# A change to a kernel

A Trainium2 kernel in raw Bass. Each change is traced through the code before it is run; then its result is given, and at the end why.

## The inputs

From the reference program:

~~~python
kernel_name = 'mk_adj_resnorm_d4_adj_r2_a3f381'
~~~

The reference program's inputs, by name, type and shape:

~~~text
x: float32 [16, 512, 128]
adj: float32 [512, 512]
L0_gnn_Wc: float32 [128, 128]
L0_gnn_bc: float32 [128]
L0_gnn_g1: float32 [128]
L0_gnn_be1: float32 [128]
L0_gnn_Wq: float32 [128, 128]
L0_gnn_Wk: float32 [128, 128]
L0_gnn_Wv: float32 [128, 128]
L0_gnn_Wo: float32 [128, 128]
L0_gnn_bo: float32 [128]
L0_gnn_g2: float32 [128]
L0_gnn_be2: float32 [128]
L0_gnn_W1: float32 [128, 256]
L0_gnn_b1: float32 [256]
L0_gnn_W2: float32 [256, 128]
L0_gnn_b2: float32 [128]
L0_gnn_g3: float32 [128]
L0_gnn_be3: float32 [128]
L1_gnn_Wg0: float32 [128, 128]
L1_gnn_bg0: float32 [128]
L1_gnn_Wg1: float32 [128, 128]
L1_gnn_bg1: float32 [128]
L1_gnn_Wih: float32 [4, 512, 128]
L1_gnn_Whh: float32 [4, 512, 128]
L1_gnn_bih: float32 [4, 512]
L1_gnn_bhh: float32 [4, 512]
L2_gnn_W1: float32 [256, 128]
L2_gnn_b1: float32 [256]
L2_gnn_g1: float32 [256]
L2_gnn_be1: float32 [256]
L2_gnn_W2: float32 [128, 256]
L2_gnn_b2: float32 [128]
L2_gnn_g2: float32 [128]
L2_gnn_be2: float32 [128]
L3_gnn_W: float32 [3, 128, 128]
L3_gnn_bias: float32 [128]
~~~

## The kernel

This version passes the check below. Parts that the changes do not touch are left out, as marked.

~~~python
from contextlib import ExitStack
import concourse.bass as bass
from concourse import mybir
ALU = mybir.AluOpType
ACT = mybir.ActivationFunctionType
AX = mybir.AxisListType
F32 = mybir.dt.float32
F32R = mybir.dt.float32r
P = 128
FULL = 4
FAST = 8
SQUARINGS = FULL + FAST + 1
MATVECS = 2
# ... lines 14 to 17 left out
def batch(b, d):
    return b[0], b[1] + d
def at(b, uses=1, use=0):
    i, off = b
    value = off * uses + use + 1
    return value if i is None else i * (2 * uses) + value
def program(nc, a, out):
    x_dram = a["x"]
    NB, N, D = x_dram.shape
    NT = N // P
    HEADS = 4
    HD = D // HEADS
# ... lines 30 to 33 left out
    LN_A = 3
# ... lines 35 to 37 left out
        nb = max(n for n in (1, 2, 4) if n * w <= 512)
# ... lines 39 to 52 left out
    with ExitStack() as ctx:
        def sb(name, shape, dtype=F32):
            return ctx.enter_context(nc.sbuf_tensor(name, shape, dtype))
        def sem(name):
            return ctx.enter_context(nc.semaphore(name))
        bank = [ctx.enter_context(nc.psum_tensor(f"bank{n}", [P, 512], F32)) for n in range(8)]
        X = sb("X", [P, NB * N])
        H = sb("H", [P, NB * N])
        adjT = sb("adjT", [P, NT, N])
        maskb = sb("maskb", [P, NT, N])
# ... lines 63 to 82 left out
        cols = sb("cols", [P, ncol])
        lbias = sb("lbias", [P, SKIPS * 4])
        token_bias = ["L0_gnn_bc", "L1_gnn_bg0", "L1_gnn_bg1"]
        biasB = sb("biasB", [P, len(token_bias), D])
# ... lines 87 to 107 stand in the diff
        def tiles(n, w=D):
            return arena[:, n, 0:NT * w].rearrange("p (t d) -> p t d", t=NT)
# ... lines 110 to 113 left out
        WhhR = H[:, 2048:4096].rearrange("p (k h) -> p k h", h=P)
        V1R = H[:, 4096:4096 + 2 * P].rearrange("p (k h) -> p k h", h=P)
        V2R = H[:, 4608:4608 + 2 * P]
        vecs = H[:, 5120:5120 + P]
# ... lines 118 to 150 stand in the diff
        dgT = arena[:, 8, :].rearrange("p (t d) -> p t d", t=NT)
        eF = [arena[:, 9 + p, :] for p in range(2)]
        bnF = [arena[:, 11 + p, :] for p in range(2)]
        enT, e2F = tiles(13), arena[:, 16, :]
        e3F = [arena[:, 14 + p, :] for p in range(2)]
        hk = arena[:, 17:20, :].rearrange("p a b -> p (a b)").rearrange("p (t c) -> p t c", t=NT)
        eoT = [tiles(20 + p) for p in range(2)]
        names = """adj_loaded weights_loaded rows_loaded pool_step ident_ready ones_ready adj_turned adjT_ready
            weights_turned weights_ready cols_turned cols_ready bias_spread bias_ready mat_ready trace_part
# ... lines 160 to 168 stand in the diff
            ahat_step ahat_ready c_z c_z_turned c_stats c_aggr c_var c_rstd c_normed c_turned c_x2 c_agg c_agF c_lin c_bn_stats
            bn1_var bn1_rstd bn1_ready d_mid d_hr d_lin d_stat d_out bn2_ready split_ready
# ... lines 171 to 176 stand in the diff
                return t[:, off * N:(off + 1) * N]
            return t[:, bass.ds(i * (2 * N) + off * N, N)]
        def hold(eng, name, value):
            eng.wait_ge(s[name], value)
# ... lines 181 to 199 stand in the diff
                step((None, b), b % 2, [n <= b for n in range(stages)], b)
            with eng.Fori(peel // 2, PAIRS) as i:
# ... lines 202 to 264 left out
        def _(pe):
            mm, tr = nc.tensor.matmul, nc.tensor.transpose
            def turn(dst, src):
                for t in range(NT):
                    ins = tr(dst[:, t * P:(t + 1) * P], src(t), ident[:])
                return ins
# ... lines 271 to 283 left out
            turn(bank[4], lambda t: V1R[:, t, :] if t < 2 else V2R[:, (t - 2) * P:(t - 1) * P]).then_inc(s["weights_turned"], 1)
# ... lines 285 to 291 left out
            mm(bank[4][:, 0:1], ones[:], small[:, 4:5], start=True, stop=True).then_inc(s["trace_spread"], 1)
            def square(i, n, src):
                pe.wait_ge(s["square_act"], i * 4 + halves_written(n))
                pe.wait_ge(s["square_dve"], i * 4 + halves_written(n))
                for m in range(NT):
# ... lines 297 to 299 left out
                    if m == 0:
                        pe.wait_ge(s["trace_part"], i * 2 + (n + 2))
                        mm(bank[4][:, 0:1], ones[:], small[:, 4:5], start=True, stop=True).then_inc(s["trace_spread"], 1)
# ... lines 303 to 309 left out
            for n in range(MATVECS + 1):
                pe.wait_ge(s["vec_ready"], n + 1)
                src = Ba if n < MATVECS else Msym
                for m in range(NT):
                    for k in range(NT):
                        ins = mm(bank[5][:, m:m + 1], src[:, k, m * P:(m + 1) * P], y0[:, k:k + 1],
                                 start=k == 0, stop=k == NT - 1)
# ... lines 317 to 419 stand in the diff
            with pe.Fori(0, SLABS // 2) as i:
                for n, (k, c, nb, w, t, last) in enumerate(steps):
# ... lines 422 to 440 left out
            mm(bank[0][:, :], ones[:], diag, start=True, stop=True).then_inc(s["diag_spread"], 1)
            pe.wait_ge(s["ahat_ready"], 1)
            def step(b, p, on, first):
                nb, lb = batch(b, -1), batch(b, -2)
                if on[0]:
# ... lines 446 to 448 left out
                    turn(bank[p], lambda t: cF[p][:, t * P:(t + 1) * P]).then_inc(s["c_z_turned"], 1)
# ... lines 450 to 479 left out
            def step(b, p, on, first):
# ... lines 481 to 491 left out
                if on[3]:
# ... lines 493 to 495 left out
                    for t in reversed(range(NT)):
                        mm(o[:, 0:(t + 1) * P], hk[:, t, D:2 * D], upT[:, t, 0:(t + 1) * P], start=t == NT - 1, stop=False,
                           skip_group_check=True)
                    for t in range(NT):
                        mm(o[:, t * P:(t + 1) * P], hk[:, t, 0:D], dgT[:, t, :], start=False, stop=False, skip_group_check=True)
                    for t in reversed(range(NT)):
                        ins = mm(o[:, t * P:N], hk[:, t, 2 * D:3 * D], loT[:, t, t * P:N], start=False, stop=t == 0,
                                 skip_group_check=True)
# ... lines 504 to 512 left out
        def _(act):
            go = nc.scalar.activation
# ... lines 515 to 517 left out
            go(cols[:], bank[5][:, 0:ncol], ACT.Copy).then_inc(s["cols_ready"], 1)
            act.wait_ge(s["bias_spread"], 1)
            go(biasB[:, :, :].rearrange("p a d -> p (a d)"), bank[6][:, 0:3 * D], ACT.Copy).then_inc(s["bias_ready"], 1)
# ... lines 521 to 528 left out
            def square(i, n, dst):
                act.wait_ge(s["scale_ready"], i * 2 + (n + 1))
                for m in (0, 2):
                    act.wait_ge(s["squared"], i * 8 + (4 * n + m + 1))
                    go(dst[:, m, :], bank[m][:, :], ACT.Copy, scale=small[:, 8:9]).then_inc(s["square_act"], 1)
# ... lines 534 to 537 left out
            for m in (0, 2):
                go(Ra[:, m, :], Ba[:, m, :], ACT.Copy).then_inc(s["square_act"], 1)
            with act.Fori(0, FAST // 2) as i:
# ... lines 541 to 594 stand in the diff
                    for p in range(2):
                        act.wait_ge(s["hs_ready"], nth(i, p, NS, n - 1, HS))
                        for g in gates[n]:
                            act.wait_ge(s[f"gates_done{p}"], i * NG + (number[n, g] + 1))
                            go(G[p][:, g, 0:nb * w], bank[4 * p + g][:, 0:nb * w], ACT.Tanh if g == 2 else ACT.Sigmoid,
                               bias=lbias[:, (k - 1) * 4 + g:(k - 1) * 4 + g + 1]).then_inc(s[f"acts_ready{p}"], 1)
                    for p in range(2):
                        act.wait_ge(s["c_ready"], nth(i, p, NS, n))
                        go(G[p][:, 2, 0:nb * w], cell[p][:, 0:nb * w], ACT.Tanh).then_inc(s["tc_ready"], 1)
            def step(b, p, on, first):
                nb = batch(b, -1)
                if on[1]:
                    hold(act, "c_turned", at(nb))
                    go(of_batch(X, nb), bank[2][:, :], ACT.Copy).then_inc(s["c_x2"], 1)
                    hold(act, "c_agg", at(nb))
                    go(of_batch(H, nb), bank[3][:, :], ACT.Copy).then_inc(s["c_agF"], 1)
# ... lines 611 to 623 left out
            def step(b, p, on, first):
                b2 = batch(b, -2)
                if on[2]:
                    act.wait_ge(s["n1_turned"], at(b2))
                    go(e3F[p], bank[1][:, :], ACT.Copy).then_inc(s["e_x3"], 1)
                if on[0]:
                    if first >= 2:
                        hold(act, "e_z", at(b2))
                    go(bnF[p], of_batch(H, b), ACT.Identity, scale=affine2[:, 0:1], bias=affine2[:, 1:2]).then_inc(s["e_bn"], 1)
                if on[2]:
                    act.wait_ge(s["e_lin"], at(b2))
                    for t in (2, 3):
                        ins = go(hk[:, t, :], bank[2 + t][:, 0:3 * D], ACT.Copy)
                    ins.then_inc(s["e_hk_b"], 1)
            run_pipe(act, step, 5)
        @block.vector
        def _(dve):
# ... lines 641 to 646 left out
            def ccol(name, c=0):
                return cols[:, col[name] + c:col[name] + c + 1]
            links = [0]
            def link(ins):
                links[0] += 1
                ins.then_inc(s["prep_dve"], 1)
                dve.wait_ge(s["prep_dve"], links[0])
# ... lines 654 to 699 left out
            v.tensor_reduce(y0, Ba, AX.X, ALU.add).then_inc(s["vec_ready"], 1)
# ... lines 701 to 708 left out
            v.tensor_reduce(small[:, 16:17], small[:, 20:24], AX.X, ALU.add).then_inc(s["dots_ready"], 1)
# ... lines 710 to 724 left out
            link(v.tensor_tensor(small[:, 48:52], small[:, 36:40], small[:, 40:44], ALU.add))
            link(v.scalar_tensor_tensor(out=small[:, 52:56], in0=small[:, 48:52], scalar=1.0, in1=small[:, 44:48], op0=ALU.add, op1=ALU.subtract))
            dve.wait_ge(s["vec_done"], MATVECS + 1)
# ... lines 728 to 734 stand in the diff
            v.sem_inc(s["d_out"], 2)
            v.sem_inc(s["out_stored0"], 16)
            v.sem_inc(s["out_stored1"], 16)
            dve.wait_ge(s["lam_ready"], 1)
            dve.wait_ge(s["bias_ready"], 1)
            def norm(src, dst, q):
# ... lines 741 to 824 stand in the diff
            with dve.Fori(0, SLABS // 2) as i:
                late = 0
                for n, (k, c, nb, w, t, last) in enumerate(steps):
                    cw = slice(0, nb * w)
                    for p in range(2):
                        if t == 0:
                            dve.wait_ge(s[f"acts_ready{p}"], i * NG + (number[n, 2] + 1))
                            v.tensor_tensor(cell[p][:, cw], G[p][:, 0, cw], G[p][:, 2, cw], ALU.mult).then_inc(s["c_ready"], 1)
                        else:
# ... lines 834 to 836 left out
                            v.tensor_tensor(G[p][:, 0, cw], G[p][:, 0, cw], G[p][:, 2, cw], ALU.mult).then_inc(s["parts_ready"], 1)
                            dve.wait_ge(s["parts_ready"], nth(i, p, NSL, late))
                            v.tensor_tensor(cell[p][:, cw], G[p][:, 0, cw], G[p][:, 1, cw], ALU.add).then_inc(s["c_ready"], 1)
                    for p in range(2):
# ... lines 841 to 848 left out
                        v.tensor_tensor(dst, g3, tc, ALU.mult).then_inc(s["hs_ready"], 1)
# ... lines 850 to 876 left out
            def step(b, p, on, first):
                lb = batch(b, -2)
                if on[0]:
                    dve.wait_ge(s["c_z_turned"], at(b))
                    stats(token_tiles(bank[p]), p, "c_stats", "c_aggr", at(b))
                    dve.wait_ge(s["c_rstd"], at(b))
                    norm(token_tiles(bank[p]), cnT[p], p).then_inc(s["c_normed"], 1)
                if on[2]:
                    hold(dve, "c_lin", at(lb))
                    for c in range(2):
                        q, off = lb
                        place = slice(off * 6, off * 6 + 6) if q is None else bass.ds(q * 12 + off * 6, 6)
                        ins = v.bn_stats(stats1[:, c, place], bank[4 + 2 * p + c][:, :])
                    ins.then_inc(s["c_bn_stats"], 1)
# ... lines 891 to 912 left out
            def step(b, p, on, first):
# ... lines 914 to 920 left out
                if on[4]:
                    q, off = b4
                    v_stored = 16 + 16 * (off // 2)
                    dve.wait_ge(s[f"out_stored{p}"], v_stored if q is None else q * 16 + v_stored)
# ... lines 925 to 929 left out
                if on[3]:
                    dve.wait_ge(s["e_out"], at(b3))
                    v.scalar_tensor_tensor(out=e2F, in0=bank[6][:, :], scalar=ccol("L3_gnn_bias"), in1=e3F[1 - p],
                                           op0=ALU.add, op1=ALU.add).then_inc(s["e_z2"], 1)
# ... lines 934 to 940 left out
        def _(pool):
# ... lines 942 to 949 left out
            def rsqrt(q, wait, value, mid, done):
                hold(pool, wait, value)
# ... lines 952 to 969 stand in the diff
            def step(b, p, on, first):
                if on[0]:
                    if first >= 2:
                        hold(pool, "c_z_turned", at(batch(b, -2)))
                    g.tensor_tensor(cF[p], of_batch(H, b), of_batch(X, b), ALU.add).then_inc(s["c_z"], 1)
                    rsqrt(p, "c_aggr", at(b), "c_var", "c_rstd")
            run_pipe(pool, step, 3)
            for n in range(3):
                pool.wait_ge(s["bn1_var"], n + 1)
                g.tensor_scalar(small[:, 2:3], small[:, 1:2], EPS, None, ALU.add).then_inc(s["pool_step"], 1)
# ... lines 980 to 990 left out
            def step(b, p, on, first):
                if on[0]:
                    if first >= 2:
                        hold(pool, "e_z_turned", at(batch(b, -2)))
                    hold(pool, "e_bn", at(b))
                    g.tensor_tensor(eF[p], bnF[p], of_batch(X, b), ALU.add).then_inc(s["e_z"], 1)
                if on[4]:
                    rsqrt(1, "n2_aggr", at(batch(b, -4)), "n2_var", "n2_rstd")
                if on[1]:
                    rsqrt(0, "n1_aggr", at(batch(b, -1)), "n1_var", "n1_rstd")
# ... lines 1001 to 1015 left out
~~~

## The check

Each version is built for the chip and then run in the instruction-level simulator with its race detector on. The run must end, and the outputs must be finite and agree with the reference within bounds. A version can fail by a data race, a semaphore race, a deadlock, NaN or inf, wrong values, a read of memory that it has not written, or a refusal by the build. The simulator fills memory that was never written with NaN and refuses most reads of bytes that still belong to an earlier tile.

## Change 1, to the kernel above

~~~diff
--- before.py
+++ after.py
@@ -87,21 +87,22 @@
         lam2 = sb("lam2", [P, 1])
         affine1 = sb("affine1", [P, 2, 2])
         affine2 = sb("affine2", [P, 2])
-        stats1 = sb("stats1", [P, 2, NB * 6])
         q_high, q_low, k_high, k_low = (sb(n, [P, N], F32R) for n in ("q_high", "q_low", "k_high", "k_low"))
         Qs = [sb(f"Qs{p}", [P, HEADS, N], F32R) for p in range(2)]
         Ks = [sb(f"Ks{p}", [P, HEADS, N], F32R) for p in range(2)]
         Ra, Rb = Qs
-        stats2 = sb("stats2", [P, NB * 6])
         st = [sb(f"st{p}", [P, NT, 6]) for p in range(2)]
         mv = [sb(f"mv{p}", [P, NT, 2]) for p in range(2)]
         vpe = [sb(f"vpe{p}", [P, NT]) for p in range(2)]
         rstd = [sb(f"rstd{p}", [P, NT]) for p in range(2)]
         negmax = [sb(f"negmax{p}", [P, NT * HEADS]) for p in range(2)]
         rinv = [sb(f"rinv{p}", [P, HEADS]) for p in range(2)]
-        vA = [sb(f"vA{p}", [P, NT, HEADS, HD + 1]) for p in range(2)]
+        VW = HD + 2
+        vA = [sb(f"vA{p}", [P, NT, HEADS, 2, VW], F32R) for p in range(2)]
+        pT_high = [sb(f"pT_high{n}", [P, 512], F32R) for n in range(2)]
+        pT_low = sb("pT_low", [P, 512], F32R)
         small = sb("small", [P, 64])
-        NSLOT = 32
+        NSLOT = 30
         arena = sb("arena", [P, NSLOT, 512])
         def slot(n, k=1):
             return arena[:, n:n + k, :]
@@ -118,33 +119,36 @@
         rows = H[:, 5632:6656]
         junk = H[:, 6656:7168]
         y0 = H[:, 7168:7172]
-        WihT = slot(24, 4).rearrange("p a (b h) -> p (a b) h", h=P)
-        WhhT = slot(28, 4).rearrange("p a (b h) -> p (a b) h", h=P)
+        WihT = slot(22, 4).rearrange("p a (b h) -> p (a b) h", h=P)
+        WhhT = slot(26, 4).rearrange("p a (b h) -> p (a b) h", h=P)
         xT = [tiles(n) for n in range(2)]
         xpF, reluF = arena[:, 2, :], arena[:, 2, :]
         yT, ynT = tiles(3), tiles(4)
         x1F = arena[:, 5, :]
-        RING = 2
-        prob = [arena[:, 6 + n, :] for n in range(RING)]
-        probT = [arena[:, 8 + n, :] for n in range(RING)]
-        oT = [tiles(12 + n) for n in range(2)]
-        oF = arena[:, 14, :]
-        zF, znT = arena[:, 15, :], tiles(16)
-        x2F, hid, x3F, xaF = arena[:, 17, :], slot(18, 2), arena[:, 20, :], arena[:, 21, :]
-        uT, h1F = tiles(22), arena[:, 23, :]
+        prob = [arena[:, 6 + n, :] for n in range(2)]
+        oT = [tiles(8 + n) for n in range(2)]
+        oF = arena[:, 10, :]
+        zF, znT = arena[:, 11, :], tiles(12)
+        x2F, hid, x3F, xaF = arena[:, 13, :], slot(14, 2), arena[:, 16, :], arena[:, 17, :]
+        uT, h1F = tiles(18), arena[:, 19, :]
         tasks = [(t, h) for t in range(NT) for h in range(HEADS)]
         TASKS = len(tasks)
-        SLOTS = TASKS + 2
-        SB = 3
+        BEFORE, AFTER, GRAPH = -18, TASKS + 3, 2 * TASKS + 11
+        score_bank = [n % 3 for n in range(TASKS - 1)] + [1]
         OB, AB0, AB1, MB, GB = 3, 4, 5, 6, 7
-        def o_region(h):
-            c = h * (HD + 1)
-            return slice(c, c + HD + 1)
+        def bank_user(n):
+            for d in range(1, TASKS):
+                if score_bank[(n - d) % TASKS] == score_bank[n]:
+                    return (n - d) % TASKS, int(n < d)
+        def o_region(h, width):
+            return slice(h * 2 * VW, h * 2 * VW + width)
         G = [slot(6 * p, 4) for p in range(2)]
         cell, hst = ([arena[:, 6 * p + 4 + n, :] for p in range(2)] for n in range(2))
         diag = arena[:, NSLOT - 1, :]
         cF = [arena[:, 9 + p, :] for p in range(2)]
         cnT = [tiles(11 + p) for p in range(2)]
+        stats1 = arena[:, 20, 0:2 * NB * 6].rearrange("p (c n) -> p c n", c=2)
+        stats2 = arena[:, 21, 0:NB * 6]
         hr = [slot(13 + 2 * p, 2) for p in range(2)]
         upT = slot(0, 4)
         loT = slot(4, 4)
@@ -160,9 +164,9 @@
             trace_spread squared scale_ready square_dve square_act vec_ready vec_done dots_ready dots_spread
             lam_ready prep_dve mask_ready hold_sem inv_trace diag_ready diag_spread
             x_loaded0 x_loaded1 x_turned agg_done xF_ready xp_ready tok_done y_ready a_stats a_aggr a_var a_rstd
-            a_normed a_turned relu_ready x1_ready x1_kept q_done k_done v_done q_high_ready k_high_ready v_ready
-            split_done stacked0 stacked1 scores_done max_ready probs_ready probs_turned probT_ready pv_done
-            rinv_ready o_ready o_turned oF_ready wo_done z_ready z_turned mlp_done g_ready w2_done
+            a_normed a_turned relu_ready x1_ready x1_kept q_done k_done v_done q_high_ready k_high_ready v_high_ready v_ready
+            split_done stacked0 stacked1 scores_done max_ready probs_ready probs_turned pT_high_ready pT_low_ready pv_done
+            o_high_ready o_sum_ready o_ready o_turned oF_ready wo_done z_ready z_turned mlp_done g_ready w2_done
             gnn_tok u_ready gnn_agg h1_ready h_done
             stats_ready aggr_ready var_ready rstd_ready ln_normed ln_turned ln_out
             gates_done0 gates_done1 acts_ready0 acts_ready1 parts_ready c_ready tc_ready hs_ready
@@ -171,6 +175,8 @@
             e_bn e_z e_z_turned n1_stats n1_aggr n1_var n1_rstd n1_normed n1_turned e_x3 e_lin e_hk_a e_hk_b e_out
             e_z2 e_z2_turned n2_stats n2_aggr n2_var n2_rstd n2_normed out_stored0 out_stored1"""
         s = {n: sem(n) for n in names.split()}
+        def v_part(p, part):
+            return vA[p][:, :, :, part, 0:HD].rearrange("p t h d -> p (t h) d")
         def of_batch(t, b):
             i, off = b
             if i is None:
@@ -181,19 +187,21 @@
             eng.sem_inc(s["hold_sem"], 1)
         def halves_written(n):
             return 2 * n + 2 + (2 if n >= FULL else 0)
+        def due(b, j, sigma):
+            k, slot_of = divmod(sigma, TASKS)
+            i, off = b
+            n = off - k if i is None else 4 + off - k
+            if slot_of != j or (i is None and not 0 <= n < NB):
+                return None
+            return batch(b, -k), n % 2, n
         def run_steps(eng, step):
-            step((None, -1), 1, False, True, False, False, -1)
-            step((None, 0), 0, True, True, False, False, 0)
-            step((None, 1), 1, True, True, True, False, 1)
-            step((None, 2), 0, True, True, True, True, 2)
-            step((None, 3), 1, True, True, True, True, 3)
+            for b in range(-2, 4):
+                step((None, b))
             with eng.Fori(2, PAIRS - 1) as i:
                 for p in range(2):
-                    step((i, p), p, True, True, True, True, 3)
-            step((None, NB - 2), 0, True, True, True, True, 3)
-            step((None, NB - 1), 1, True, False, True, True, 3)
-            step((None, NB), 0, False, False, True, True, 3)
-            step((None, NB + 1), 1, False, False, False, True, 3)
+                    step((i, p))
+            for b in range(NB - 2, NB + 3):
+                step((None, b))
         def run_pipe(eng, step, stages):
             peel = 4
             for b in range(peel):
@@ -317,103 +325,110 @@
                 ins.then_inc(s["vec_done"], 1)
             pe.wait_ge(s["dots_ready"], 1)
             mm(bank[4][:, 0:2], ones[:], small[:, 16:18], start=True, stop=True).then_inc(s["dots_spread"], 1)
-            def step(b, p, att, before, after, graph, first=0):
-                nb, ab, gb = batch(b, 1), batch(b, -1), batch(b, -2)
-                for j in range(SLOTS):
-                    if att and j < TASKS:
+            def step(b):
+                for j in range(TASKS):
+                    if d := due(b, j, j):
+                        x, p, seen = d
                         t, h = tasks[j]
                         if j == 0:
-                            q, off = b
+                            q, off = x
                             v = 32 * 16 * (off // 2 + 1)
                             pe.wait_ge(s[f"stacked{p}"], v if q is None else q * (32 * 16) + v)
-                            if first > 0:
-                                pe.wait_ge(s["probT_ready"], at(ab, TASKS, TASKS - 1))
-                        if j >= SB:
-                            pe.wait_ge(s["probT_ready"], at(b, TASKS, j - SB))
-                        mm(bank[j % SB][:, :], Qs[p][:, h, t * P:(t + 1) * P], Ks[p][:, h, :], start=True, stop=True) \
+                        user, back = bank_user(j)
+                        if back <= seen:
+                            pe.wait_ge(s["pT_low_ready"], at(batch(x, -back), TASKS, user))
+                        mm(bank[score_bank[j]][:, :], Qs[p][:, h, t * P:(t + 1) * P], Ks[p][:, h, :], start=True, stop=True) \
                             .then_inc(s["scores_done"], 1)
-                    if before and j == 0:
-                        q, off = nb
-                        pe.wait_ge(s[f"x_loaded{1 - p}"], 16 * (off // 2 + 1) if q is None else q * 16 + 16 * (off // 2 + 1))
-                        if first > -1:
-                            pe.wait_ge(s["v_ready"], at(b))
-                            pe.wait_ge(s["split_done"], at(b))
-                        turn(bank[AB0], lambda t: xT[1 - p][:, t, :]).then_inc(s["x_turned"], 1)
+                    if d := due(b, j, BEFORE):
+                        x, p, seen = d
+                        q, off = x
+                        pe.wait_ge(s[f"x_loaded{p}"], 16 * (off // 2 + 1) if q is None else q * 16 + 16 * (off // 2 + 1))
+                        if seen >= 1:
+                            pe.wait_ge(s["v_ready"], at(batch(x, -1)))
+                            pe.wait_ge(s["split_done"], at(batch(x, -1)))
+                        turn(bank[AB0], lambda t: xT[p][:, t, :]).then_inc(s["x_turned"], 1)
                         for t in range(NT):
-                            ins = mm(bank[AB1][:, :], xT[1 - p][:, t, :], adjT[:, t, :], start=t == 0, stop=t == NT - 1)
+                            ins = mm(bank[AB1][:, :], xT[p][:, t, :], adjT[:, t, :], start=t == 0, stop=t == NT - 1)
                         ins.then_inc(s["agg_done"], 1)
-                    if before and j == 2:
-                        pe.wait_ge(s["xp_ready"], at(nb))
+                    if d := due(b, j, BEFORE + 2):
+                        pe.wait_ge(s["xp_ready"], at(d[0]))
                         for t in range(NT):
                             ins = mm(bank[AB0][:, t * D:(t + 1) * D], xpF[:, t * P:(t + 1) * P], W["Wc"][:], start=True, stop=True)
                         ins.then_inc(s["tok_done"], 1)
-                    if before and j == 4:
-                        pe.wait_ge(s["a_normed"], at(nb))
+                    if d := due(b, j, BEFORE + 5):
+                        pe.wait_ge(s["a_normed"], at(d[0]))
                         turn(bank[AB1], lambda t: ynT[:, t, :]).then_inc(s["a_turned"], 1)
-                    if before and j == 6:
-                        pe.wait_ge(s["x1_ready"], at(nb))
+                    if d := due(b, j, BEFORE + 7):
+                        pe.wait_ge(s["x1_ready"], at(d[0]))
                         mm(bank[AB0][:, :], W["Wq"][:], x1F, start=True, stop=True).then_inc(s["q_done"], 1)
                         mm(bank[AB1][:, :], W["Wk"][:], x1F, start=True, stop=True).then_inc(s["k_done"], 1)
-                    if before and j == 8:
-                        pe.wait_ge(s["split_done"], at(nb))
+                    if d := due(b, j, BEFORE + 9):
+                        pe.wait_ge(s["split_done"], at(d[0]))
                         for t in range(NT):
                             ins = mm(bank[AB0][:, t * D:(t + 1) * D], x1F[:, t * P:(t + 1) * P], W["Wv"][:], start=True, stop=True)
                         ins.then_inc(s["v_done"], 1)
-                    if after and j == 0:
-                        pe.wait_ge(s["o_ready"], at(ab, NT, NT - 1))
-                        if first > 1:
-                            pe.wait_ge(s["ln_out"], at(gb, LN_A, 2))
-                        turn(bank[MB], lambda t: oT[1 - p][:, t, :]).then_inc(s["o_turned"], 1)
-                    if after and j == 1:
-                        pe.wait_ge(s["oF_ready"], at(ab))
+                    if d := due(b, j, AFTER):
+                        x, p, seen = d
+                        pe.wait_ge(s["o_ready"], at(x, NT, NT - 1))
+                        if seen >= 1:
+                            pe.wait_ge(s["ln_out"], at(batch(x, -1), LN_A, 2))
+                        turn(bank[MB], lambda t: oT[p][:, t, :]).then_inc(s["o_turned"], 1)
+                    if d := due(b, j, AFTER + 1):
+                        pe.wait_ge(s["oF_ready"], at(d[0]))
                         mm(bank[MB][:, :], W["Wo"][:], oF, start=True, stop=True).then_inc(s["wo_done"], 1)
                     for use, slot_z, slot_n in ((0, 3, 5), (1, 9, 11), (2, 13, 15)):
-                        if after and j == slot_z:
-                            pe.wait_ge(s["z_ready"], at(ab, LN_A, use))
+                        if d := due(b, j, AFTER + slot_z):
+                            pe.wait_ge(s["z_ready"], at(d[0], LN_A, use))
                             turn(bank[MB], lambda t: zF[:, t * P:(t + 1) * P]).then_inc(s["z_turned"], 1)
-                        if after and j == slot_n:
-                            pe.wait_ge(s["ln_normed"], at(ab, LN_A, use))
+                        if d := due(b, j, AFTER + slot_n):
+                            pe.wait_ge(s["ln_normed"], at(d[0], LN_A, use))
                             turn(bank[MB], lambda t: znT[:, t, :]).then_inc(s["ln_turned"], 1)
-                    if after and j == 6:
-                        pe.wait_ge(s["ln_out"], at(ab, LN_A, 0))
-                        if first > 2:
-                            pe.wait_ge(s["h_done"], at(batch(b, -3)))
+                    if d := due(b, j, AFTER + 6):
+                        x, p, seen = d
+                        pe.wait_ge(s["ln_out"], at(x, LN_A, 0))
+                        if seen >= 2:
+                            pe.wait_ge(s["h_done"], at(batch(x, -2)))
                         mm(bank[MB][:, :], W1[:, 0:P], x2F, start=True, stop=True)
                         mm(bank[GB][:, :], W1[:, P:2 * P], x2F, start=True, stop=True).then_inc(s["mlp_done"], 1)
-                    if after and j == 8:
-                        pe.wait_ge(s["g_ready"], at(ab))
+                    if d := due(b, j, AFTER + 8):
+                        pe.wait_ge(s["g_ready"], at(d[0]))
                         for c in range(2):
                             ins = mm(bank[MB][:, :], W2[:, c, :], hid[:, c, :], start=c == 0, stop=c == 1)
                         ins.then_inc(s["w2_done"], 1)
-                    for v, slot_u, slot_g, src, w in ((0, 8, 10, xaF, "Wg0"), (1, 12, 14, h1F, "Wg1")):
-                        if graph and j == slot_u:
+                    for v, src, w in ((0, xaF, "Wg0"), (1, h1F, "Wg1")):
+                        if d := due(b, j, GRAPH + 4 * v):
                             if v == 0:
-                                pe.wait_ge(s["ln_out"], at(gb, LN_A, 2))
+                                pe.wait_ge(s["ln_out"], at(d[0], LN_A, 2))
                             else:
-                                pe.wait_ge(s["h1_ready"], at(gb))
+                                pe.wait_ge(s["h1_ready"], at(d[0]))
                             for t in range(NT):
                                 ins = mm(bank[GB][:, t * D:(t + 1) * D], src[:, t * P:(t + 1) * P], W[w][:], start=True, stop=True)
                             ins.then_inc(s["gnn_tok"], 1)
-                        if graph and j == slot_g:
-                            pe.wait_ge(s["u_ready"], at(gb, 2, v))
+                        if d := due(b, j, GRAPH + 4 * v + 2):
+                            pe.wait_ge(s["u_ready"], at(d[0], 2, v))
                             for t in range(NT):
                                 ins = mm(bank[GB][:, :], uT[:, t, :], adjT[:, t, :], start=t == 0, stop=t == NT - 1)
                             ins.then_inc(s["gnn_agg"], 1)
-                    n = j - 1
-                    if att and 0 <= n < TASKS:
-                        pe.wait_ge(s["probs_ready"], at(b, TASKS, n))
-                        turn(bank[n % SB], lambda m: prob[n % RING][:, m * P:(m + 1) * P]).then_inc(s["probs_turned"], 1)
-                    n = j - 2
-                    if att and 0 <= n < TASKS:
+                    n = (j - 1) % TASKS
+                    if d := due(b, j, n + 1):
+                        pe.wait_ge(s["probs_ready"], at(d[0], TASKS, n))
+                        turn(bank[score_bank[n]], lambda m: prob[n % 2][:, m * P:(m + 1) * P]).then_inc(s["probs_turned"], 1)
+                    n = (j - 2) % TASKS
+                    if d := due(b, j, n + 2):
+                        x, p, seen = d
                         t, h = tasks[n]
-                        pe.wait_ge(s["probT_ready"], at(b, TASKS, n))
                         if h == 0 and t > 0:
-                            pe.wait_ge(s["o_ready"], at(b, NT, t - 1))
-                        elif h == 0 and first > 0:
-                            pe.wait_ge(s["o_ready"], at(ab, NT, NT - 1))
+                            pe.wait_ge(s["o_ready"], at(x, NT, t - 1))
+                        elif h == 0 and seen >= 1:
+                            pe.wait_ge(s["o_ready"], at(batch(x, -1), NT, NT - 1))
+                        pe.wait_ge(s["pT_high_ready"], at(x, TASKS, n))
                         for m in range(NT):
-                            ins = mm(bank[OB][:, o_region(h)], probT[n % RING][:, m * P:(m + 1) * P], vA[p][:, m, h, :],
-                                     start=m == 0, stop=m == NT - 1)
+                            mm(bank[OB][:, o_region(h, 2 * VW)], pT_high[n % 2][:, m * P:(m + 1) * P],
+                               vA[p][:, m, h, :, :].rearrange("p a d -> p (a d)"), start=m == 0, stop=False, skip_group_check=True)
+                        pe.wait_ge(s["pT_low_ready"], at(x, TASKS, n))
+                        for m in range(NT):
+                            ins = mm(bank[OB][:, o_region(h, VW)], pT_low[:, m * P:(m + 1) * P], vA[p][:, m, h, 0, :],
+                                     start=False, stop=m == NT - 1, skip_group_check=True)
                         ins.then_inc(s["pv_done"], 1)
             run_steps(pe, step)
             pe.wait_ge(s["h_done"], NB)
@@ -541,54 +556,53 @@
                 square(i, FULL, Rb)
                 square(i, FULL + 1, Ra)
             square(0, FULL + FAST, Ba)
-            def step(b, p, att, before, after, graph, first=0):
-                nb, ab, gb = batch(b, 1), batch(b, -1), batch(b, -2)
-                for j in range(SLOTS):
-                    if att and j < TASKS:
-                        act.wait_ge(s["max_ready"], at(b, TASKS, j))
-                        go(prob[j % RING], prob[j % RING], ACT.Exp, bias=negmax[p][:, j:j + 1], scale=-1.0).then_inc(s["probs_ready"], 1)
-                    if before and j == 0:
-                        hold(act, "x_turned", at(nb))
-                        go(of_batch(X, nb), bank[AB0][:, :], ACT.Copy).then_inc(s["xF_ready"], 1)
-                    if before and j == 4:
-                        act.wait_ge(s["a_turned"], at(nb))
+            def step(b):
+                for j in range(TASKS):
+                    if d := due(b, j, j):
+                        x, p, seen = d
+                        act.wait_ge(s["max_ready"], at(x, TASKS, j))
+                        go(prob[j % 2], prob[j % 2], ACT.Exp, bias=negmax[p][:, j:j + 1], scale=-1.0).then_inc(s["probs_ready"], 1)
+                    if d := due(b, j, BEFORE):
+                        hold(act, "x_turned", at(d[0]))
+                        go(of_batch(X, d[0]), bank[AB0][:, :], ACT.Copy).then_inc(s["xF_ready"], 1)
+                    if d := due(b, j, BEFORE + 5):
+                        act.wait_ge(s["a_turned"], at(d[0]))
                         go(reluF, bank[AB1][:, :], ACT.Relu, scale=c1("L0_gnn_g1"), bias=c1("L0_gnn_be1")).then_inc(s["relu_ready"], 1)
-                    if before and j == 6:
-                        act.wait_ge(s["q_done"], at(nb))
+                    if d := due(b, j, BEFORE + 7):
+                        act.wait_ge(s["q_done"], at(d[0]))
                         go(q_high[:], bank[AB0][:, :], ACT.Copy, scale=-float(HD) ** -0.5).then_inc(s["q_high_ready"], 1)
-                        act.wait_ge(s["k_done"], at(nb))
+                        act.wait_ge(s["k_done"], at(d[0]))
                         go(k_high[:], bank[AB1][:, :], ACT.Copy).then_inc(s["k_high_ready"], 1)
-                    if before and j == 8:
-                        act.wait_ge(s["v_done"], at(nb))
-                        go(vA[1 - p][:, :, :, 0:HD].rearrange("p t h d -> p (t h) d"),
-                           bank[AB0][:, :].rearrange("p (k d) -> p k d", d=HD), ACT.Copy).then_inc(s["v_ready"], 1)
-                    if after and j == 0:
-                        act.wait_ge(s["o_turned"], at(ab))
+                    if d := due(b, j, BEFORE + 9):
+                        act.wait_ge(s["v_done"], at(d[0]))
+                        go(v_part(d[1], 0), bank[AB0][:, :].rearrange("p (k d) -> p k d", d=HD), ACT.Copy).then_inc(s["v_high_ready"], 1)
+                    if d := due(b, j, AFTER):
+                        act.wait_ge(s["o_turned"], at(d[0]))
                         go(oF, bank[MB][:, :], ACT.Copy).then_inc(s["oF_ready"], 1)
-                    if after and j == 5:
-                        act.wait_ge(s["ln_turned"], at(ab, LN_A, 0))
+                    if d := due(b, j, AFTER + 5):
+                        act.wait_ge(s["ln_turned"], at(d[0], LN_A, 0))
                         go(x2F, bank[MB][:, :], ACT.Identity, scale=c1("L0_gnn_g2"), bias=c1("L0_gnn_be2")).then_inc(s["ln_out"], 1)
-                    if after and j == 6:
-                        act.wait_ge(s["mlp_done"], at(ab))
+                    if d := due(b, j, AFTER + 6):
+                        act.wait_ge(s["mlp_done"], at(d[0]))
                         go(hid[:, 0, :], bank[MB][:, :], ACT.Gelu, bias=c1("L0_gnn_b1", 0))
                         go(hid[:, 1, :], bank[GB][:, :], ACT.Gelu, bias=c1("L0_gnn_b1", 1)).then_inc(s["g_ready"], 1)
-                    if after and j == 11:
-                        act.wait_ge(s["ln_turned"], at(ab, LN_A, 1))
+                    if d := due(b, j, AFTER + 11):
+                        act.wait_ge(s["ln_turned"], at(d[0], LN_A, 1))
                         go(x3F, bank[MB][:, :], ACT.Identity, scale=c1("L0_gnn_g3"), bias=c1("L0_gnn_be3")).then_inc(s["ln_out"], 1)
-                    if after and j == 15:
-                        hold(act, "ln_turned", at(ab, LN_A, 2))
-                        go(of_batch(X, ab), bank[MB][:, :], ACT.Copy)
+                    if d := due(b, j, AFTER + 15):
+                        hold(act, "ln_turned", at(d[0], LN_A, 2))
+                        go(of_batch(X, d[0]), bank[MB][:, :], ACT.Copy)
                         go(xaF, bank[MB][:, :], ACT.Copy).then_inc(s["ln_out"], 1)
-                    if graph and j == 10:
-                        act.wait_ge(s["gnn_agg"], at(gb, 2, 0))
+                    if d := due(b, j, GRAPH + 2):
+                        act.wait_ge(s["gnn_agg"], at(d[0], 2, 0))
                         go(h1F, bank[GB][:, :], ACT.Relu).then_inc(s["h1_ready"], 1)
-                    if graph and j == 14:
-                        hold(act, "gnn_agg", at(gb, 2, 1))
-                        go(of_batch(H, gb), bank[GB][:, :], ACT.Relu).then_inc(s["h_done"], 1)
-                    n = j - 1
-                    if att and 0 <= n < TASKS:
-                        act.wait_ge(s["probs_turned"], at(b, TASKS, n))
-                        go(probT[n % RING], bank[n % SB][:, :], ACT.Copy).then_inc(s["probT_ready"], 1)
+                    if d := due(b, j, GRAPH + 6):
+                        hold(act, "gnn_agg", at(d[0], 2, 1))
+                        go(of_batch(H, d[0]), bank[GB][:, :], ACT.Relu).then_inc(s["h_done"], 1)
+                    n = (j - 1) % TASKS
+                    if d := due(b, j, n + 1):
+                        act.wait_ge(s["probs_turned"], at(d[0], TASKS, n))
+                        go(pT_high[n % 2][:], bank[score_bank[n]][:, :], ACT.Copy).then_inc(s["pT_high_ready"], 1)
             run_steps(act, step)
             with act.Fori(0, SLABS // 2) as i:
                 for n, (k, c, nb, w, t, last) in enumerate(steps):
@@ -728,7 +742,8 @@
             dve.wait_ge(s["weights_turned"], 2)
             dve.wait_ge(s["weights_ready"], 2)
             for p in range(2):
-                v.memset(vA[p][:], 1.0)
+                link(v.memset(vA[p][:].bitcast(F32), 0.0))
+                v.memset(vA[p][:, :, :, 0, HD:HD + 1].bitcast(F32), 1.0)
             v.tensor_scalar(lam2[:], small[:, 33:34], 2.0, None, ALU.mult).then_inc(s["lam_ready"], 1)
             v.sem_inc(s["hs_ready"], HS)
             v.sem_inc(s["n2_normed"], 1)
@@ -741,84 +756,94 @@
                 for t in range(NT):
                     ins = v.tensor_scalar(dst[:, t, :], src[:, t, :], mv[q][:, t, 0:1], rstd[q][:, t:t + 1], ALU.subtract, ALU.mult)
                 return ins
-            def step(b, p, att, before, after, graph, first=0):
-                nb, ab, gb = batch(b, 1), batch(b, -1), batch(b, -2)
+            def step(b):
                 mbT = bank[MB][:, :].rearrange("p (t d) -> p t d", t=NT)
-                for j in range(SLOTS + 1):
-                    if att and j < TASKS:
-                        hold(dve, "scores_done", at(b, TASKS, j))
-                        v.tensor_tensor_reduce(out=prob[j % RING], in0=bank[j % SB][:, :], in1=maskb[:, tasks[j][0], :], scale=1.0,
+                for j in range(TASKS):
+                    n = (j - 2) % TASKS
+                    if d := due(b, j, n + 2):
+                        x, p, seen = d
+                        if n > 0:
+                            dve.wait_ge(s["pv_done"], at(x, TASKS, n - 1))
+                        elif seen >= 1:
+                            dve.wait_ge(s["pv_done"], at(batch(x, -1), TASKS, TASKS - 1))
+                        dve.wait_ge(s["pT_high_ready"], at(x, TASKS, n))
+                        v.tensor_tensor(pT_low[:], bank[score_bank[n]][:, :], pT_high[n % 2][:].bitcast(F32), ALU.subtract) \
+                            .then_inc(s["pT_low_ready"], 1)
+                    if d := due(b, j, j):
+                        x, p, seen = d
+                        hold(dve, "scores_done", at(x, TASKS, j))
+                        v.tensor_tensor_reduce(out=prob[j % 2], in0=bank[score_bank[j]][:, :], in1=maskb[:, tasks[j][0], :], scale=1.0,
                                                scalar=3.0e38, op0=ALU.add, op1=ALU.min, accum_out=negmax[p][:, j:j + 1]) \
                             .then_inc(s["max_ready"], 1)
-                    n = j - 3
-                    if att and 0 <= n < TASKS and tasks[n][1] == HEADS - 1:
+                    n = (j - 3) % TASKS
+                    if tasks[n][1] == HEADS - 1 and (d := due(b, j, n + 3)):
+                        x, p, seen = d
                         t = tasks[n][0]
-                        o4 = bank[OB][:, 0:HEADS * (HD + 1)].rearrange("p (h d) -> p h d", h=HEADS)
-                        dve.wait_ge(s["pv_done"], at(b, TASKS, n))
-                        v.reciprocal(rinv[p][:, :].rearrange("p (h o) -> p h o", o=1), o4[:, :, HD:HD + 1]).then_inc(s["rinv_ready"], 1)
-                        dve.wait_ge(s["rinv_ready"], at(b, NT, t))
-                        v.tensor_tensor(oT[p][:, t, :].rearrange("p (h d) -> p h d", h=HEADS), o4[:, :, 0:HD],
-                                        rinv[p][:, :].rearrange("p (h o) -> p h o", o=1).to_broadcast([P, HEADS, HD]), ALU.mult) \
+                        o4 = bank[OB][:, 0:HEADS * 2 * VW].rearrange("p (h a d) -> p h a d", h=HEADS, a=2)
+                        o = oT[p][:, t, :].rearrange("p (h d) -> p h d", h=HEADS)
+                        dve.wait_ge(s["pv_done"], at(x, TASKS, n))
+                        v.reciprocal(rinv[p][:, :].rearrange("p (h o) -> p h o", o=1), o4[:, :, 0, HD:HD + 1])
+                        v.tensor_copy(o, o4[:, :, 0, 0:HD]).then_inc(s["o_high_ready"], 1)
+                        dve.wait_ge(s["o_high_ready"], at(x, NT, t))
+                        v.tensor_tensor(o, o, o4[:, :, 1, 0:HD], ALU.add).then_inc(s["o_sum_ready"], 1)
+                        dve.wait_ge(s["o_sum_ready"], at(x, NT, t))
+                        v.tensor_tensor(o, o, rinv[p][:, :].rearrange("p (h o) -> p h o", o=1).to_broadcast([P, HEADS, HD]), ALU.mult) \
                             .then_inc(s["o_ready"], 1)
-                    if before and j == 0:
-                        dve.wait_ge(s["agg_done"], at(nb))
-                        dve.wait_ge(s["xF_ready"], at(nb))
-                        v.scalar_tensor_tensor(out=xpF, in0=bank[AB1][:, :], scalar=lam2[:, 0:1], in1=of_batch(X, nb),
+                    if d := due(b, j, BEFORE + 1):
+                        dve.wait_ge(s["agg_done"], at(d[0]))
+                        dve.wait_ge(s["xF_ready"], at(d[0]))
+                        v.scalar_tensor_tensor(out=xpF, in0=bank[AB1][:, :], scalar=lam2[:, 0:1], in1=of_batch(X, d[0]),
                                                op0=ALU.mult, op1=ALU.subtract).then_inc(s["xp_ready"], 1)
-                    if before and j == 2:
-                        dve.wait_ge(s["tok_done"], at(nb))
+                    if d := due(b, j, BEFORE + 3):
+                        dve.wait_ge(s["tok_done"], at(d[0]))
                         v.tensor_tensor(yT, bank[AB0][:, :].rearrange("p (t d) -> p t d", t=NT),
                                         biasB[:, 0:1, :].to_broadcast([P, NT, D]), ALU.add).then_inc(s["y_ready"], 1)
-                        dve.wait_ge(s["y_ready"], at(nb))
+                        dve.wait_ge(s["y_ready"], at(d[0]))
                         for t in range(NT):
                             ins = v.bn_stats(st[0][:, t, :], yT[:, t, :])
                         ins.then_inc(s["a_stats"], 1)
-                        hold(dve, "a_stats", at(nb))
+                        hold(dve, "a_stats", at(d[0]))
                         for t in range(NT):
                             ins = v.bn_aggr(mv[0][:, t, :], st[0][:, t, :])
                         ins.then_inc(s["a_aggr"], 1)
-                    if before and j == 3:
-                        dve.wait_ge(s["a_rstd"], at(nb))
+                    if d := due(b, j, BEFORE + 4):
+                        dve.wait_ge(s["a_rstd"], at(d[0]))
                         norm(yT, ynT, 0).then_inc(s["a_normed"], 1)
-                    if before and j == 5:
-                        dve.wait_ge(s["relu_ready"], at(nb))
-                        if first > -1:
-                            dve.wait_ge(s["x1_kept"], at(b))
-                        v.tensor_tensor(x1F, reluF, of_batch(X, nb), ALU.add).then_inc(s["x1_ready"], 1)
-                    if before and j == 6:
-                        dve.wait_ge(s["q_high_ready"], at(nb))
+                    if d := due(b, j, BEFORE + 8):
+                        dve.wait_ge(s["q_high_ready"], at(d[0]))
                         v.scalar_tensor_tensor(out=q_low[:], in0=bank[AB0][:, :], scalar=-float(HD) ** -0.5,
                                                in1=q_high[:].bitcast(F32), op0=ALU.mult, op1=ALU.subtract)
-                        dve.wait_ge(s["k_high_ready"], at(nb))
+                        dve.wait_ge(s["k_high_ready"], at(d[0]))
                         v.tensor_tensor(k_low[:], bank[AB1][:, :], k_high[:].bitcast(F32), ALU.subtract).then_inc(s["split_done"], 1)
-                    if after and j == 1:
-                        dve.wait_ge(s["wo_done"], at(ab))
-                        dve.wait_ge(s["x1_kept"], at(ab))
-                        v.scalar_tensor_tensor(out=zF, in0=bank[MB][:, :], scalar=ccol("L0_gnn_bo"), in1=of_batch(H, ab),
+                    if d := due(b, j, BEFORE + 10):
+                        dve.wait_ge(s["v_high_ready"], at(d[0]))
+                        v.tensor_tensor(v_part(d[1], 1), bank[AB0][:, :].rearrange("p (k d) -> p k d", d=HD),
+                                        v_part(d[1], 0).bitcast(F32), ALU.subtract).then_inc(s["v_ready"], 1)
+                    if d := due(b, j, AFTER + 1):
+                        dve.wait_ge(s["wo_done"], at(d[0]))
+                        dve.wait_ge(s["x1_kept"], at(d[0]))
+                        v.scalar_tensor_tensor(out=zF, in0=bank[MB][:, :], scalar=ccol("L0_gnn_bo"), in1=of_batch(H, d[0]),
                                                op0=ALU.add, op1=ALU.add).then_inc(s["z_ready"], 1)
-                    if after and j == 8:
-                        dve.wait_ge(s["w2_done"], at(ab))
+                    if d := due(b, j, AFTER + 8):
+                        dve.wait_ge(s["w2_done"], at(d[0]))
                         v.scalar_tensor_tensor(out=zF, in0=bank[MB][:, :], scalar=ccol("L0_gnn_b2"), in1=x2F,
                                                op0=ALU.add, op1=ALU.add).then_inc(s["z_ready"], 1)
-                    if after and j == 12:
-                        dve.wait_ge(s["ln_out"], at(ab, LN_A, 1))
-                        v.tensor_tensor(zF, x3F, of_batch(X, ab), ALU.add).then_inc(s["z_ready"], 1)
                     for use, slot_s, slot_n in ((0, 3, 4), (1, 9, 10), (2, 13, 14)):
-                        if after and j == slot_s:
-                            dve.wait_ge(s["z_turned"], at(ab, LN_A, use))
+                        if d := due(b, j, AFTER + slot_s):
+                            dve.wait_ge(s["z_turned"], at(d[0], LN_A, use))
                             for t in range(NT):
                                 ins = v.bn_stats(st[1][:, t, :], mbT[:, t, :])
                             ins.then_inc(s["stats_ready"], 1)
-                            hold(dve, "stats_ready", at(ab, LN_A, use))
+                            hold(dve, "stats_ready", at(d[0], LN_A, use))
                             for t in range(NT):
                                 ins = v.bn_aggr(mv[1][:, t, :], st[1][:, t, :])
                             ins.then_inc(s["aggr_ready"], 1)
-                        if after and j == slot_n:
-                            dve.wait_ge(s["rstd_ready"], at(ab, LN_A, use))
+                        if d := due(b, j, AFTER + slot_n):
+                            dve.wait_ge(s["rstd_ready"], at(d[0], LN_A, use))
                             norm(mbT, znT, 1).then_inc(s["ln_normed"], 1)
-                    for n, slot_u in ((0, 9), (1, 12)):
-                        if graph and j == slot_u:
-                            dve.wait_ge(s["gnn_tok"], at(gb, 2, n))
+                    for n in range(2):
+                        if d := due(b, j, GRAPH + 4 * n + 1):
+                            dve.wait_ge(s["gnn_tok"], at(d[0], 2, n))
                             v.tensor_tensor(uT, bank[GB][:, :].rearrange("p (t d) -> p t d", t=NT),
                                             biasB[:, 1 + n:2 + n, :].to_broadcast([P, NT, D]), ALU.add).then_inc(s["u_ready"], 1)
             run_steps(dve, step)
@@ -952,18 +977,21 @@
                 g.tensor_scalar(vpe[q][:], mv[q][:, :, 1], EPS, None, ALU.add).then_inc(s[mid], 1)
                 pool.wait_ge(s[mid], value)
                 g.tensor_tensor(rstd[q][:], vpe[q][:], halves[:, 0:NT], ALU.pow).then_inc(s[done], 1)
-            def step(b, p, att, before, after, graph, first=0):
-                nb, ab = batch(b, 1), batch(b, -1)
-                if before:
-                    rsqrt(0, "a_aggr", at(nb), "a_var", "a_rstd")
-                if after:
-                    rsqrt(1, "aggr_ready", at(ab, LN_A, 0), "var_ready", "rstd_ready")
-                if before:
-                    hold(pool, "x1_ready", at(nb))
-                    g.tensor_copy(of_batch(H, nb), x1F).then_inc(s["x1_kept"], 1)
-                if after:
-                    for use in (1, 2):
-                        rsqrt(1, "aggr_ready", at(ab, LN_A, use), "var_ready", "rstd_ready")
+            def step(b):
+                for j in range(TASKS):
+                    if d := due(b, j, BEFORE + 3):
+                        rsqrt(0, "a_aggr", at(d[0]), "a_var", "a_rstd")
+                    if d := due(b, j, BEFORE + 6):
+                        hold(pool, "relu_ready", at(d[0]))
+                        g.tensor_tensor(x1F, reluF, of_batch(X, d[0]), ALU.add).then_inc(s["x1_ready"], 1)
+                        hold(pool, "x1_ready", at(d[0]))
+                        g.tensor_copy(of_batch(H, d[0]), x1F).then_inc(s["x1_kept"], 1)
+                    if d := due(b, j, AFTER + 12):
+                        hold(pool, "ln_out", at(d[0], LN_A, 1))
+                        g.tensor_tensor(zF, x3F, of_batch(X, d[0]), ALU.add).then_inc(s["z_ready"], 1)
+                    for use, slot_s in ((0, 3), (1, 9), (2, 13)):
+                        if d := due(b, j, AFTER + slot_s):
+                            rsqrt(1, "aggr_ready", at(d[0], LN_A, use), "var_ready", "rstd_ready")
             run_steps(pool, step)
             pool.wait_ge(s["hs_ready"], HS + NS * SLABS)
             g.tensor_tensor(small[:, 56:60], small[:, 52:56], halves[:, 0:4], ALU.pow).then_inc(s["ahat_step"], 1)
~~~

### Trace

1. The hunks, in order.
- Tiles: `stats1`/`stats2` move into arena slots 20 and 21. `vA` becomes F32R `[P,4,4,2,34]`. New `pT_high` ×2 and `pT_low`. `NSLOT` goes 32 to 30.
- Arena map: `WihT` 22–25, `WhhT` 26–29; attention tiles compacted into 0–19. `score_bank`, `bank_user`, `BEFORE`, `AFTER`, `GRAPH` are new.
- Names: `v_high_ready`, `pT_high_ready`, `pT_low_ready`, `o_high_ready`, `o_sum_ready` in; `probT_ready`, `rinv_ready` out.
- `due`/`run_steps` replace the flag schedule.
- PE, ACT, DVE and Pool steps are rewritten. PV becomes a high/low product, and the x1 sum and third `zF` move to Pool.
- `vA` gets a zero memset and a ones column.

2. Does `due` cover every batch once? `BEFORE = -18` gives k=-2, slot 14; `AFTER = 19` gives k=1, slot 3; `GRAPH = 43` gives k=2, slot 11; the last stage, 49, is k=3, slot 1. Steps run b=-2..3, then 4..NB-3 in the loop, then NB-2..NB+2. At b=-2, k=-2 yields batch 0; at b=NB+2, k=3 yields NB-1. In the loop b+2 ≤ NB-1 and b-3 ≥ 1, so unconditional return is right. For `(i, 2)` the load wait is `q*16 + 32`, batch 2i+4 with count i+2... the batch is 2i+2, whose own parity count is i+2: 16(i+2), equal. Parity `4+off-k` matches.

3. Score banks: tasks 0..14 use n%3, so 12→0, 13→1, 14→2, and 15→1. Previous users: task 15 from 13, next task 0 from 12, task 1 from 15, task 2 from 14, the last three with back=1. PE at slot 15 waits `pT_low_ready` of 13. DVE emits it first in slot 15, needing `pv_done` 12 (PE slot 14) and `pT_high` 13 (ACT slot 14). No cycle. Task 1 waits on 15, emitted at DVE slot 1 after `pv_done` 14 at PE slot 0. Closed, and first trips are guarded by `back <= seen`.

4. Double buffers. `pT_high[n%2]` is rewritten after `probs_turned(n)`, which PE signals after pv(n-2), itself after `pT_low_ready(n-2)`; both readers are done. Single `pT_low` waits `pv_done(n-1)`, across batches `pv_done(x-1,15)`. `prob[j%2]` is rewritten after `scores_done(j)`, issued after the turn of j-2; the Trainium skill states matmuls complete in program order.

5. Does PV accumulate correctly in bank 3? For head h the first matmul has `start=m == 0` over 68 columns at 68h. The Trainium skill's PSUM page says this clears bits over the whole bank, not data; earlier heads are already finished, so they keep their values. The remaining high matmuls and the four low ones (34 columns, `start=False`) add where bits are set. Column HD of part 0 sums P_high + P_low; part 1's pad is zero. The final `stop` covers only 34 of 68 columns, but `skip_group_check=True` is passed, and the skill says `last_mm` has no effect. The heads end at 4·68 = 272 columns, below 512.

6. Normalisation: `reciprocal` then `tensor_copy` with one increment, waits, add, waits, multiply. The add takes one PSUM input. Increment on the later instruction of the in-order queue covers `rinv`. PE's h==0 matmul waits `o_ready`, after all bank reads. For `oT[p]`, batch x's writes follow `pv_done(x,3)`, after PE's slot-3 turn of x-2.

7. Who orders `v_low` before the high matmuls of the last batch, where no later BEFORE waits `v_ready`? They wait `pT_high_ready(x,0)`, which follows `probs_turned`, `probs_ready` and `max_ready(x,0)`; that DVE instruction is after the `v_low` subtraction at slot 8 of x-1. Ordered. `vA[p]` rewriting at slot 7 follows `v_done(x)`, after pv(x-2,15) at slot 1.

8. BEFORE reuse: turn(x) into AB0 and AB1 at slot 14 of x-2 waits `v_ready(x-1)` and `split_done(x-1)` (slots 8 and 6). `q_high(x)` at slot 5 of x-1 follows `q_done`, after PE waited `stacked(x-1)` at slot 0, so the stacking DMAs have read it. `x1F` on Pool follows `relu_ready(x)`, after v matmul(x-1). `xpF`/`reluF` in slot 2: the next xp write follows `agg_done`, after PE waited `x1_ready(x-1)`.

9. `z_ready` is now raised by DVE (uses 0, 1) and Pool (use 2). Can a wait be met by the wrong one? Pool's increment needs `ln_out` use 1, downstream of PE's wait for use 1; the next DVE increment needs `wo_done(x+1)`, issued by PE after its wait for use 2. The increments are totally ordered against waits.

10. AFTER and GRAPH cycles. PE slot 0 waits Pool's slot-15 `zF`, fed by ACT slot 14. PE slot 3 waits `ln_out` from slot 2. Bank 7: mlp(x) at slot 9 waits `h_done(x-2)`, finished at slot 1; graph token matmul of x-1 at slot 11 comes after AFTER+8 in the same slot, which waits `g_ready(x)`. Pool's order 0, 1, 4, 6, 12, 15 follows its producers. No circular wait.

11. Arena: `eoT` also holds 20 and 21, but it is written at stage 4 of the last pipe, after the statistics are folded. `diag` at 29 lies in `WhhT` as it lay before. Lines 110 to 113 may place preamble tiles in slots 22 or 23; they are not printed.

12. Space: `vA` +4480, `pT` +6144, arena -4096, statistics -72·NB. With NB=16, growth is 5376 bytes; printed tiles make roughly 201,440 bytes, against about 212,800 usable. The weight tiles of lines 63–82 are unseen, so the total cannot be formed.

13. Operands: F32R moving sizes 68 and 34 are even; Pool touches only SBUF. The memsets go through `bitcast(F32)` with exact 0 and 1, and `link` orders the first before the ones column.

14. Forecast: no printed line leaves an access unordered or a wait unmet. The riskiest new access is the high matmul's read of `v_low`, closed by `pe.wait_ge(s["pT_high_ready"], at(x, TASKS, n))`. Residual doubt is a build refusal over space or the F32R memset. A pass is expected.

Verdict before the run: it passes the check (chance of passing: 75 in 100).

### Result

The version passed the check.

## Why change 1 passed

A near version deadlocked:

~~~text
DeadlockException: Deadlock detected!
simulate(): machine quiescent with 43 timeline(s) still parked — deadlock:
  core 0 I-109: parked on SemWait { wait: SyncWait { sync_type: semaphore, id: 156, ant_name: Some("split_done"), wait_mode: sem_ge_reg, wait_value: None, wait_reg: Some("SP_tmp_98") }, receive_overhead_ns: 0 }
  core 0 I-4890: parked on SemWait { wait: SyncWait { sync_type: semaphore, id: 160, ant_name: Some("max_ready"), wait_mode: sem_ge_imm, wait_value: Some(16), wait_reg: None }, receive_overhead_ns: 8 }
[cut]
~~~

From that version to this one:

~~~diff
--- before.py
+++ after.py
@@ -760,4 +760,14 @@
                 mbT = bank[MB][:, :].rearrange("p (t d) -> p t d", t=NT)
                 for j in range(TASKS):
+                    n = (j - 2) % TASKS
+                    if d := due(b, j, n + 2):
+                        x, p, seen = d
+                        if n > 0:
+                            dve.wait_ge(s["pv_done"], at(x, TASKS, n - 1))
+                        elif seen >= 1:
+                            dve.wait_ge(s["pv_done"], at(batch(x, -1), TASKS, TASKS - 1))
+                        dve.wait_ge(s["pT_high_ready"], at(x, TASKS, n))
+                        v.tensor_tensor(pT_low[:], bank[score_bank[n]][:, :], pT_high[n % 2][:].bitcast(F32), ALU.subtract) \
+                            .then_inc(s["pT_low_ready"], 1)
                     if d := due(b, j, j):
                         x, p, seen = d
@@ -780,14 +790,4 @@
                         v.tensor_tensor(o, o, rinv[p][:, :].rearrange("p (h o) -> p h o", o=1).to_broadcast([P, HEADS, HD]), ALU.mult) \
                             .then_inc(s["o_ready"], 1)
-                    n = (j - 2) % TASKS
-                    if d := due(b, j, n + 2):
-                        x, p, seen = d
-                        if n > 0:
-                            dve.wait_ge(s["pv_done"], at(x, TASKS, n - 1))
-                        elif seen >= 1:
-                            dve.wait_ge(s["pv_done"], at(batch(x, -1), TASKS, TASKS - 1))
-                        dve.wait_ge(s["pT_high_ready"], at(x, TASKS, n))
-                        v.tensor_tensor(pT_low[:], bank[score_bank[n]][:, :], pT_high[n % 2][:].bitcast(F32), ALU.subtract) \
-                            .then_inc(s["pT_low_ready"], 1)
                     if d := due(b, j, BEFORE + 1):
                         dve.wait_ge(s["agg_done"], at(d[0]))
~~~

The easiest place to break is the score bank reused after only two tasks. `score_bank` gives task 15 bank 1, last used by task 13; every task from 3 to 14 reuses a bank three tasks old. PE at slot 15 therefore waits for `pT_low_ready` of task 13, which is produced by DVE, also at slot 15 (`n = (j - 2) % TASKS`). The passing version places that subtraction before `hold(dve, "scores_done", at(x, TASKS, j))`, so it can run on `pv_done` of task 12 and `pT_high_ready` of task 13, both from slot 14.

The near version put the same lines after the score block. DVE then waits for the scores of task 15, PE withholds them until `pT_low_ready` of task 13 arrives, and DVE cannot reach that instruction. The message fits: one wait is parked on `max_ready` at 16, which is `at` for batch 0, task 15, so it is likely ACT's. The SP wait on `split_done` is likely a consequence. Task 1 after task 15 has the same distance of two, and the move protects it as well (not run alone). The rule comes from the code: a queue must not wait on something that depends on its own later instruction.

On a chip. No chip run of this version is shown, and a pass in the simulator leaves that open.

The trace in hindsight. The forecast was right. Step 3 decided it: it found 13→15 and 15→1 as two-task reuses and noted that "DVE emits it first in slot 15", which is exactly what separates the two versions. The last step named the `v_low` read as the riskiest access instead; that access is ordered, but the near version broke at step 3's place. Step 11 (statistics folded before `eoT`) rests on left-out lines. The result settles the open doubts about a build refusal over space or the F32R memset.

To carry over. When a bank rotation is shortened in a software pipeline, find the pair of tasks with the smallest reuse distance and check that, in that slot, the consumer's queue emits the releasing instruction before it waits for the new fill.
